# A change to a kernel

A Trainium2 kernel in raw Bass. Each change is traced through the code before it is run; then its result is given, and at the end why.

## The inputs

From the reference program:

~~~python
kernel_name = 'mk_seq_preln_d1_jaxref_r4_aff5db'
_drawn_inputs = setup_inputs
def setup_inputs(seed: int=0):
    np.random.seed(seed)
    _w = jnp.asarray
    def _L0_attn_setup():
        import jax, jax.numpy as jnp
        import numpy as np
        WINDOW = 16
        B, S, E, H = (2, 512, 256, 16)
        HD = E // H
        def _blocked_mask(seq_len: int) -> jnp.ndarray:
            i = jnp.arange(seq_len)[:, None]
            j = jnp.arange(seq_len)[None, :]
            return (j <= i) & (j >= i - WINDOW)
        key = jax.random.key(seed)
        k1, k2, k3, k4, k5, k6 = jax.random.split(key, 6)
        input_embeddings = jax.random.normal(k1, (B, S, E), dtype=jnp.float32)
        token_ids = jax.random.randint(k2, (B, S), 0, 8000, dtype=jnp.int64)
        in_proj_weight = jax.random.normal(k3, (3 * E, E), dtype=jnp.float32) * 0.02
        in_proj_bias = jax.random.normal(k4, (3 * E,), dtype=jnp.float32) * 0.02
        out_proj_weight = jax.random.normal(k5, (E, E), dtype=jnp.float32) * 0.02
        out_proj_bias = jax.random.normal(k6, (E,), dtype=jnp.float32) * 0.02
        return {'input_embeddings': input_embeddings, 'token_ids': token_ids, 'in_proj_weight': in_proj_weight, 'in_proj_bias': in_proj_bias, 'out_proj_weight': out_proj_weight, 'out_proj_bias': out_proj_bias}
    _L0_attn_in = _L0_attn_setup()
    def _L0_ffn_setup():
        import jax, jax.numpy as jnp
        import numpy as np
        D_MODEL = 256
        key = jax.random.key(seed)
        k_x, k_w, k_a1, k_a2 = jax.random.split(key, 4)
        x = jax.random.normal(k_x, (4, 512, D_MODEL), dtype=jnp.float32)
        weight = jax.random.normal(k_w, (D_MODEL, D_MODEL), dtype=jnp.float32) * 0.02
        aux_weight1 = jax.random.normal(k_a1, (D_MODEL, D_MODEL), dtype=jnp.float32) * 0.02
        aux_weight2 = jax.random.normal(k_a2, (D_MODEL, D_MODEL), dtype=jnp.float32) * 0.02
        bias = jnp.zeros((D_MODEL,), dtype=jnp.float32)
        return {'x': x, 'weight': weight, 'aux_weight1': aux_weight1, 'aux_weight2': aux_weight2, 'bias': bias}
    _L0_ffn_in = _L0_ffn_setup()
    _d = {'L0_attn_input_embeddings': _L0_attn_in['input_embeddings'], 'L0_attn_token_ids': _L0_attn_in['token_ids'], 'L0_attn_in_proj_weight': _L0_attn_in['in_proj_weight'], 'L0_attn_in_proj_bias': _L0_attn_in['in_proj_bias'], 'L0_attn_out_proj_weight': _L0_attn_in['out_proj_weight'], 'L0_attn_out_proj_bias': _L0_attn_in['out_proj_bias'], 'L0_ffn_weight': _L0_ffn_in['weight'], 'L0_ffn_aux_weight1': _L0_ffn_in['aux_weight1'], 'L0_ffn_aux_weight2': _L0_ffn_in['aux_weight2'], 'L0_ffn_bias': _L0_ffn_in['bias']}
    _x0 = _d['L0_attn_input_embeddings']
    _d['L0_attn_input_embeddings'] = jax.random.normal(jax.random.fold_in(jax.random.key(seed), 1), (4, 2048, 256), dtype=_x0.dtype)
    del _x0
    return _d
def setup_inputs(seed=0):
    import zlib
    import numpy as np
    out = dict(_drawn_inputs(seed))
    spreads = {'L0_ffn_bias': (0.0, 2.0)}
    factors = {'L0_attn_in_proj_weight': 8.0,
     'L0_attn_in_proj_bias': 8.0,
     'L0_attn_out_proj_weight': 8.0,
     'L0_attn_out_proj_bias': 12.593,
     'L0_ffn_weight': 8.0,
     'L0_ffn_aux_weight1': 8.0,
     'L0_ffn_aux_weight2': 8.0}
    for name, (base, spread) in spreads.items():
        noise = np.random.default_rng([zlib.crc32(name.encode()), seed]).standard_normal(out[name].shape)
        drawn = base * np.exp(spread * noise) if base else spread * noise
        out[name] = jnp.asarray(drawn.astype(out[name].dtype))
    for name, factor in factors.items():
        out[name] = (out[name] * factor).astype(out[name].dtype)
    return out
~~~

## The kernel

This version passes the check below. Parts that the changes do not touch are left out, as marked.

~~~python
from collections import namedtuple
from contextlib import ExitStack
from itertools import count
import concourse.bass as bass
from concourse import mybir
F32 = mybir.dt.float32
BF16 = mybir.dt.bfloat16
F16 = mybir.dt.float16
I32 = mybir.dt.int32
ALU = mybir.AluOpType
ACT = mybir.ActivationFunctionType
AX = mybir.AxisListType
P = 128
BATCH, SEQ, EMB, HEADS = 4, 2048, 256, 16
# ... lines 15 to 25 left out
PARTS = 3
Q_ROWS = (0, 0, 1, 0, 2, 1)
K_ROWS = (0, 1, 0, 2, 0, 1)
DOT = len(Q_ROWS) * HD
CONTRACT = DOT + PARTS
FAST_Q = (0, 0, 1)
FAST_K = (0, 1, 0)
FAST_DOT = len(FAST_Q) * HD
FAST_ROWS = FAST_DOT + 1
HALF_P = P // 2
PASS_HEADS = HEADS // HALVES
QUADS = PASS_HEADS // 2
KEYS = HALF_P
KBLOCKS = SEQ // KEYS
KPC = CHUNK // KEYS
V_COLS = HD + 1
V_ROW = HALVES * HG * V_COLS
V_SIZE = KBLOCKS * V_ROW + 2 * HD
RING = 6
STEP = HALVES * KBLOCKS
LAG = 4
TURN_AT = (8, 9, 10, 11)
QK_AT = ((13, 14, 15, 16), (18, 19, 20, 21), (33, 34, 35, 37), (39, 40, 41, 42))
FOLD_AT = (56, 60)
Y_AT = ((23, 24, 25, 26), (28, 29, 30, 31))
V_AT = ((44, 45, 46, 47), (51, 52, 53, 54))
LATE = 2
LATE_V_AT = (((0, 0, 1, 1), (3, 3, 5, 6)), ((8, 9, 10, 11), (13, 14, 15, 16)))
FIRST_TURN_AT = (18, 19, 20, 21)
FIRST_QK_AT = ((23, 24, 25, 26), (28, 29, 30, 31)) + QK_AT[2:]
NORM_AT = 49
F_TURN_AT = {True: (56, 57, 58, 59), False: (41, 42, 43, 44)}
F_AT = {True: ((61, 62, 63, 64), (66, 67, 69, 70)), False: ((47, 48, 49, 50), (52, 53, 54, 55))}
SQUASH_AT = {True: 73, False: 58}
TANH_EDGE = 7.90531110763549805
# ... lines 61 to 67 stand in the diff
STORE_AT = (45, 46, 48, 49)
RESULT_AT = 40
SCALE_UP = 1024.0
GUARD_K = 4096.0
GUARD_Q = SCALE_UP * SCALE_UP / GUARD_K
HEADROOM = 32.0
NORM2_LIMIT = 3600.0
BOUND2_LIMIT = 57600.0
BAND = P + WINDOW
FAST_BAND = KEYS + WINDOW
LEAST_SUM = 1e-26
SUM_FLOOR = 1e-30
MARGIN = 1.02
NEG = -3.0e38
TAIL = NCH - 1
Part = namedtuple("Part", "sync pool vector scalar tensor")
def carry(eng, passed):
    eng.sem_inc(passed, 1)
def bass_preln_layer(nc, x, w_qkv_t, b_qk, b_v, b_v_sides, w_o_t, b_o, w1_t, a1_t, a2, b_f, out):
    q_parts = nc.dram_tensor("q_parts", (PAIRS, 2, P, SEQ), F16, kind="Internal").ap()
    k_parts = nc.dram_tensor("k_parts", (PAIRS, 2, P, SEQ), F16, kind="Internal").ap()
    guard_keys = nc.dram_tensor("guard_keys", (1, HEADS // 2, SEQ), F16, kind="Internal").ap()
    row_inverse = nc.dram_tensor("row_inverse", (HEADS, CHUNK), F32, kind="Internal").ap()
    q_exact = nc.dram_tensor("q_exact", (PAIRS, PARTS, P, SEQ), BF16, kind="Internal").ap()
    k_exact = nc.dram_tensor("k_exact", (PAIRS, PARTS, P, SEQ), BF16, kind="Internal").ap()
    row_guards = nc.dram_tensor("row_guards", (PAIRS, PARTS, HEADS // HALVES, SEQ), BF16, kind="Internal").ap()
    v_ones = nc.dram_tensor("v_ones", (PAIRS, 2, P, KBS, HG * 2 * HD), F32, kind="Internal").ap()
    context = nc.dram_tensor("context", (PAIRS, P, SEQ), F32, kind="Internal").ap()
    with ExitStack() as ctx:
        def sb(name, shape, dt=F32):
            return ctx.enter_context(nc.sbuf_tensor(name, shape, dt))
        def sem(name):
            return ctx.enter_context(nc.semaphore(name))
        keep = {
            "ident": sb("ident", [P, P]),
# ... lines 103 to 158 left out
def first_batch(nc, keep, lay, x, w_qkv_t, b_qk, b_v_sides, q_parts, k_parts, guard_keys):
    with ExitStack() as ctx:
        def sb(name, shape, dt=F32):
            return ctx.enter_context(nc.sbuf_tensor(name, shape, dt))
# ... lines 163 to 258 left out
        def _(pool):
# ... lines 260 to 265 left out
            def rsqrt(c):
                pool.wait_ge(stats_done, c + 1)
                pool.tensor_tensor(var_eps[:], mean_var[:, :, 1], keep["eps"][:], ALU.add).then_inc(pool_step, 1)
                pool.wait_ge(pool_step, next(pool_steps))
                pool.tensor_tensor(rstd[:], var_eps[:], keep["minus_half"][:], ALU.pow).then_inc(rstd_done, 1)
            def set_ones(buffer, done):
                columns = lay["vs"][buffer][:, 0:KBLOCKS * V_ROW].rearrange("p (n d) -> p n d", d=V_COLS)
                pool.memset(columns[:, :, HD:V_COLS], 1.0).then_inc(cleared, 1)
                pool.memset(lay["vs"][buffer][:, KBLOCKS * V_ROW:], 1.0).then_inc(cleared, 1)
# ... lines 275 to 306 left out
            pool.tensor_tensor(product[:], qk_max[:, 0:1], qk_max[:, 1:2], ALU.mult).then_inc(pool_step, 1)
            pool.wait_ge(pool_step, next(pool_steps))
# ... lines 309 to 312 left out
            pool.wait_ge(pool_step, next(pool_steps))
            pool.tensor_scalar(shift[:], bound[:], -MARGIN * GUARD_Q, HEADROOM * GUARD_Q, ALU.mult,
                               ALU.add).then_inc(shift_done, 1)
        @block.vector
        def _(dve):
# ... lines 318 to 327 left out
            def normalise_b(c):
# ... lines 329 to 331 left out
                for t in range(TPC):
                    last = dve.tensor_scalar(xn[:, t], xin[:, c, t], mean_var[:, t, 0:1], rstd[:, t:t + 1],
                                             ALU.subtract, ALU.mult)
                last.then_inc(xn_done, 1)
            def split(c, j):
                par = c % 2
                dve.wait_ge(qk_copied, c * 4 + j + 1)
                dve.tensor_scalar(parts[:, par, j, 0], qk_f[:, j], SCALE_UP, None, ALU.mult).then_inc(high_done, 1)
                dve.wait_ge(high_done, c * 4 + j + 1)
                dve.scalar_tensor_tensor(out=parts[:, par, j, 1], in0=qk_f[:, j], scalar=SCALE_UP,
                                         in1=parts[:, par, j, 0], op0=ALU.mult, op1=ALU.subtract).then_inc(low_done, 1)
# ... lines 343 to 356 left out
            def take_v(c):
# ... lines 358 to 360 left out
                for k in range(KPC // 4):
                    dve.wait_ge(v_ready, (c - LATE) * 2 + k + 1)
                    at = (c * KPC + k * 4) * V_ROW
                    dve.tensor_tensor(
                        vs[:, at:at + 4 * V_ROW].rearrange("p (k n d) -> p k n d", k=4, d=V_COLS)[:, :, :, 0:HD],
                        ps_v[:, k * 4:k * 4 + 4].rearrange("p k (n d) -> p k n d", d=HD),
                        keep["bias_v"][:].rearrange("p (n d) -> p n d", d=HD).unsqueeze(1).to_broadcast(
                            [P, 4, HALVES * HG, HD]), ALU.add).then_inc(v_copied, 1)
# ... lines 369 to 385 left out
            dve.tensor_scalar(guard[:], keep["zeros"][:], shift[:], None, ALU.add).then_inc(guard_done, 1)
# ... lines 387 to 479 left out
                for half in range(2):
                    project_v(c, half)
def key_order(qc):
    return [(KPC * qc + 2 * KPC + i) % KBLOCKS for i in range(KBLOCKS)]
def masked_columns(qc, kb):
    at = kb * KEYS - qc * CHUNK
    lo, hi = max(at, 0), min(at + FAST_BAND, CHUNK)
    return (lo, hi - lo, lo - at) if lo < hi else None
def stream(nc, keep, lay, x, w_o_t, b_o, b_f, w1_t, a1_t, a2, q_parts, k_parts, row_inverse, out):
    with ExitStack() as ctx:
        def sb(name, shape, dt=F32):
            return ctx.enter_context(nc.sbuf_tensor(name, shape, dt))
        def bank(name, shape):
            return ctx.enter_context(nc.psum_tensor(name, shape, F32))
        def sem(name):
            return ctx.enter_context(nc.semaphore(name))
        ident, w_qkv, bias_qk, head_of = keep["ident"], keep["w_qkv"], keep["bias_qk"], keep["head_of"]
        qs, ks = lay["qs"], lay["ks"]
        probs = sb("probs", [P, RING, HG, CHUNK])
        raw = sb("raw", [P, 2, CHUNK])
        ctx_in = sb("ctx_in", [P, HALVES, CHUNK])
        inverse = sb("inverse", [P, HALVES, CHUNK])
        sums = sb("sums", [P, 64])
        sums_floor = sb("sums_floor", [P, 64])
        sums_inv = sb("sums_inv", [P, 64])
        sums_fine = sb("sums_fine", [P, 64])
        xin = sb("s_xin", [P, TPC, EMB])
        xt = sb("s_xt", [P, HALVES, CHUNK])
        qk_f = sb("s_qk_f", [P, 2, CHUNK])
        squares = sb("s_squares", [P, 4, CHUNK], BF16)
        parts = sb("s_parts", [P, 4, 2, CHUNK], F16)
        x2s = [tile[:].rearrange("p (t e) -> p t e", e=EMB) for tile in lay["shared"]]
        late_xt = [tile[:].rearrange("p (k t) -> p k t", k=HALVES) for tile in lay["shared"]]
        f_xn = sb("s_f_xn", [P, TPC, EMB])
        f_xt = sb("s_f_xt", [P, HALVES, CHUNK])
# ... lines 515 to 521 stand in the diff
        rstd = sb("s_rstd", [P, TPC])
        f_stats = sb("s_f_stats", [P, TPC, 6])
        f_mean_var = sb("s_f_mean_var", [P, TPC, 2])
        f_var_eps = sb("s_f_var_eps", [P, TPC])
        f_rstd = sb("s_f_rstd", [P, TPC])
        qk_sq = sb("s_qk_sq", [HEADS, 2, CPB])
        qk_max = sb("s_qk_max", [HEADS, 2])
        product = sb("s_product", [HEADS, 1])
        bound = sb("s_bound", [HEADS, 1])
        shift = sb("s_shift", [HEADS, 1])
        guard = lay["guard"]
        fine = sb("s_fine", [P, 1])
        bad = sb("s_bad", [P, 1])
        any_bad = sb("s_any_bad", [P, 1])
        over = sb("s_over", [HEADS, 3, BATCH])
        over_any = sb("s_over_any", [HEADS, 1])
        scores = bank("scores", [P, HG, CHUNK])
        outs = bank("outs", [P, 2, CHUNK])
        spare = [bank("spare0", [P, CHUNK]), bank("spare1", [P, CHUNK])]
        dve_step = sem("dve_step")
        dve_steps = count(1)
        pool_step = sem("pool_step")
        pool_steps = count(1)
        scored = sem("scored")
        exped = sem("exped")
        masked = sem("masked")
        summed = sem("summed")
        out_free = sem("out_free")
        ctx_moved = sem("ctx_moved")
        sums_in = sem("sums_in")
        inverted = sem("inverted")
        checked = sem("checked")
        inverse_out = sem("inverse_out")
        fine_set = sem("fine_set")
        inverse_in = sem("inverse_in")
# ... lines 557 to 595 left out
        pre_done = sem("s_pre_done")
        under_done = sem("under_done")
        under_inverted = sem("under_inverted")
        squash_done = sem("s_squash_done")
# ... lines 600 to 604 left out
        a1t, a2s, w1t, a12 = f_xn[:, 0:2], f_xn[:, 2:4], pre[:, 0:2], pre[:, 2:4]
# ... lines 606 to 631 left out
        def _(sp):
# ... lines 633 to 675 left out
            def store_result(c, t, u):
                sp.wait_ge(result_done, c + 1)
                at_unit(u)
                sp.dma_start(out_tiles[c][:, t], pre[:, t]).then_inc(stored, 16)
# ... lines 680 to 738 left out
            for t in range(TPC):
                sp.wait_ge(result_done, TAIL + t + 1)
                sp.dma_start(out_tiles[NCH - 1][:, t], pre[:, t]).then_inc(stored, 16)
            sp.wait_ge(stored, NCH * TPC * 16)
        @block.gpsimd
        def _(pool):
            bias = keep["bias_o"][:].unsqueeze(1).to_broadcast([P, TPC, EMB])
            def rsqrt(step):
                pool.wait_ge(stats_done, step + 1)
                pool.tensor_tensor(var_eps[:], mean_var[:, :, 1], keep["eps"][:], ALU.add).then_inc(pool_step, 1)
                pool.wait_ge(pool_step, next(pool_steps))
                pool.tensor_tensor(rstd[:], var_eps[:], keep["minus_half"][:], ALU.pow).then_inc(rstd_done, 1)
            def add_bias(c):
                if c == 0:
                    pool.wait_ge(rest_in, 3 * 16)
                pool.wait_ge(x2_in, (c + 1) * TPC * 16)
                pool.tensor_tensor(x2s[c % 2], x2s[c % 2], bias, ALU.add).then_inc(biased, 1)
            def square(step, j):
                pool.wait_ge(qk_copied, step * 4 + j + 1)
                if step:
                    pool.wait_ge(norms_ready, step)
                pool.tensor_tensor(squares[:, j], qk_f[:, j % 2], qk_f[:, j % 2], ALU.mult).then_inc(squared, 1)
            def f_rsqrt(c):
                pool.wait_ge(f_stats_done, c + 1)
                pool.tensor_tensor(f_var_eps[:], f_mean_var[:, :, 1], keep["eps"][:], ALU.add).then_inc(pool_step, 1)
                pool.wait_ge(pool_step, next(pool_steps))
                pool.tensor_tensor(f_rstd[:], f_var_eps[:], keep["minus_half"][:], ALU.pow).then_inc(f_rstd_done, 1)
            def guard_of(b):
                pool.wait_ge(max_done, 2 * b + 2)
                pool.tensor_tensor(product[:], qk_max[:, 0:1], qk_max[:, 1:2], ALU.mult).then_inc(pool_step, 1)
                pool.wait_ge(pool_step, next(pool_steps))
                pool.tensor_copy(keep["worst"][:, 0:2, b + 1], qk_max[:]).then_inc(worst_done, 1)
                pool.tensor_copy(keep["worst"][:, 2:3, b + 1], product[:]).then_inc(worst_done, 1)
                pool.tensor_tensor(bound[:], product[:], keep["half_power"][:], ALU.pow).then_inc(pool_step, 1)
                pool.wait_ge(pool_step, next(pool_steps))
                if b:
                    pool.wait_ge(guard_done, b)
                pool.tensor_scalar(shift[:], bound[:], -MARGIN * GUARD_Q, HEADROOM * GUARD_Q, ALU.mult,
                                   ALU.add).then_inc(shift_done, 1)
# ... lines 778 to 786 stand in the diff
                for term in TANH_UNDER[2:]:
                    finished(pool.tensor_tensor(under[:], under[:], t_square[:], ALU.mult))
                    last = pool.tensor_scalar(under[:], under[:], term, 1.0, ALU.add, ALU.mult)
                    if term == TANH_UNDER[-1]:
                        last.then_inc(under_done, 1)
                    else:
                        finished(last)
                finished(pool.tensor_scalar(t_over[:], t_square[:], TANH_OVER[0], TANH_OVER[1], ALU.mult, ALU.add))
                for term in TANH_OVER[2:]:
# ... lines 796 to 827 stand in the diff
                    if step % CPB == CPB - 1:
                        guard_of(step // CPB)
            add_bias(NCH - 1)
            pool.wait_ge(fine_ready, 3)
            pool.partition_all_reduce(any_bad[:], bad[:], P, bass.bass_isa.ReduceOp.max).then_inc(all_bad, 1)
            for t in range(TPC):
                column = slice(t, t + 1)
                pool.wait_ge(f_stats_done, TAIL + t + 1)
                pool.tensor_tensor(f_var_eps[:, column], f_mean_var[:, t, 1:2], keep["eps"][:, column], ALU.add
                                   ).then_inc(pool_step, 1)
                pool.wait_ge(pool_step, next(pool_steps))
                pool.tensor_tensor(f_rstd[:, column], f_var_eps[:, column], keep["minus_half"][:, column], ALU.pow
                                   ).then_inc(f_rstd_done, 1)
        @block.vector
        def _(dve):
            def mask(u):
                _, qc, _, _, kb = unit(u)
                lo, cols, at = masked_columns(qc, kb)
                dve.wait_ge(exped, 2 * u + 2)
                tiles = probs[:, u % RING, :, lo:lo + cols]
                keep_row = keep["allowed"][:, at:at + cols].unsqueeze(1).to_broadcast([P, HG, cols])
                dve.tensor_tensor(tiles, tiles, keep_row, ALU.mult).then_inc(masked, 1)
            def evacuate(step, hg):
                n = step * HALVES + hg
                dve.wait_ge(summed, (n + 1) * KBLOCKS)
                if n:
                    dve.wait_ge(ctx_moved, n * 128)
                    dve.wait_ge(sums_in, n * 32)
                dve.tensor_copy(raw[:, 0], outs[:, 0])
                dve.tensor_copy(raw[:, 1], outs[:, 1]).then_inc(out_free, 1)
            def invert(c, hg):
                n = c * HALVES + hg
                rows = slice(hg * HALF_P, (hg + 1) * HALF_P)
                dve.wait_ge(sums_in, n * 32 + 32)
                dve.tensor_scalar(sums_floor[rows], sums[rows], SUM_FLOOR, None, ALU.max).then_inc(dve_step, 1)
# ... lines 863 to 865 left out
                dve.scalar_tensor_tensor(out=sums_fine[rows], in0=sums[rows], scalar=LEAST_SUM, in1=sums_fine[rows],
                                         op0=ALU.is_ge, op1=ALU.mult).then_inc(checked, 1)
                dve.wait_ge(dve_step, next(dve_steps))
                if c:
                    dve.wait_ge(inverse_out, (n - 1) * 16)
                dve.reciprocal(sums_inv[rows], sums_floor[rows]).then_inc(inverted, 1)
            def scale_context(c, half):
                dve.wait_ge(ctx_moved, (c * HALVES + half + 1) * 128)
                dve.wait_ge(inverse_in, (c * HALVES + half + 1) * 16)
                dve.tensor_tensor(ctx_in[:, half], ctx_in[:, half], inverse[:, half], ALU.mult).then_inc(ctx_scaled, 1)
# ... lines 876 to 886 left out
            def normalise(step, pair):
                dve.wait_ge(stats_done, step + 1)
                dve.wait_ge(rstd_done, step + 1)
                for t in (2 * pair, 2 * pair + 1):
                    last = dve.tensor_scalar(xin[:, t], xin[:, t], mean_var[:, t, 0:1], rstd[:, t:t + 1],
                                             ALU.subtract, ALU.mult)
                last.then_inc(xn_done, 1)
            def copy_turned(step):
                dve.wait_ge(turned, step + 1)
                dve.wait_ge(v_ready, (step + LATE) * 2)
                for part in range(2):
                    dve.tensor_copy(xt[:].rearrange("p k (t r i) -> p r k t i", r=2, i=HALF_P)[:, part],
                                    spare[part][:].rearrange("p (k t i) -> p k t i", k=HALVES, t=TPC)
                                    ).then_inc(turn_copied, 1)
            def take_qk(step, j):
# ... lines 902 to 907 left out
                dve.tensor_scalar(qk_f[:, j % 2], spare[0][:], scale, bias_qk[:, j:j + 1], ALU.mult, ALU.add
                                  ).then_inc(dve_step, 1)
                dve.wait_ge(dve_step, next(dve_steps))
                dve.scalar_tensor_tensor(out=qk_f[:, j % 2], in0=spare[1][:], scalar=scale, in1=qk_f[:, j % 2],
                                         op0=ALU.mult, op1=ALU.add).then_inc(qk_copied, 1)
# ... lines 913 to 915 left out
                dve.tensor_scalar(parts[:, j, 0], qk_f[:, j % 2], SCALE_UP, None, ALU.mult).then_inc(high_done, 1)
            def split_low(step, j):
                dve.wait_ge(high_done, step * 4 + j + 1)
                dve.scalar_tensor_tensor(out=parts[:, j, 1], in0=qk_f[:, j % 2], scalar=SCALE_UP, in1=parts[:, j, 0],
                                         op0=ALU.mult, op1=ALU.subtract).then_inc(low_done, 1)
            def take_v(step, half):
# ... lines 922 to 926 left out
                columns = lay["vs"][b % 2][:, at:at + 4 * V_ROW].rearrange(
                    "p (k n d) -> p k n d", k=4, d=V_COLS)[:, :, :, 0:HD]
                dve.tensor_tensor(
                    columns, spare[0][:].rearrange("p (k n d) -> p k n d", k=4, d=HD),
                    keep["bias_v"][:].rearrange("p (n d) -> p n d", d=HD).unsqueeze(1).to_broadcast(
                        [P, 4, HALVES * HG, HD]), ALU.add).then_inc(dve_step, 1)
                dve.wait_ge(dve_step, next(dve_steps))
                dve.tensor_tensor(columns, columns, spare[1][:].rearrange("p (k n d) -> p k n d", k=4, d=HD),
                                  ALU.add).then_inc(v_copied, 1)
            def take_norms(step):
# ... lines 937 to 941 left out
                dve.tensor_copy(both, spare[0][0:HALF_P]).then_inc(dve_step, 1)
                dve.wait_ge(dve_step, next(dve_steps))
                dve.tensor_tensor(both, both, spare[1][0:HALF_P], ALU.add).then_inc(dve_step, 1)
                dve.wait_ge(dve_step, next(dve_steps))
# ... lines 946 to 954 left out
            def write_guard(b):
# ... lines 956 to 958 left out
                dve.tensor_scalar(guard[:], keep["zeros"][:], shift[:], None, ALU.add).then_inc(guard_done, 1)
            def add_attention(c, pair):
# ... lines 961 to 963 left out
                dve.tensor_tensor(tiles, tiles, spare[0][:].rearrange("p (t e) -> p t e", t=2), ALU.add
                                  ).then_inc(dve_step, 1)
                dve.wait_ge(dve_step, next(dve_steps))
                dve.tensor_tensor(tiles, tiles, spare[1][:].rearrange("p (t e) -> p t e", t=2), ALU.add
# ... lines 968 to 970 left out
                for t in (2 * pair, 2 * pair + 1):
                    dve.bn_stats(f_stats[:, t], x2s[c % 2][:, t]).then_inc(f_stats_step, 1)
            def f_mean_variance(c):
                dve.wait_ge(f_stats_step, c * TPC + TPC)
                if c:
                    dve.wait_ge(f_rstd_done, c)
                for t in range(TPC):
                    last = dve.bn_aggr(f_mean_var[:, t], f_stats[:, t])
                last.then_inc(f_stats_done, 1)
            def f_normalise(c, pair):
                dve.wait_ge(f_stats_done, c + 1)
                dve.wait_ge(f_rstd_done, c + 1)
                if c:
                    dve.wait_ge(f_turned, c)
                for t in (2 * pair, 2 * pair + 1):
                    last = dve.tensor_scalar(f_xn[:, t], x2s[c % 2][:, t], f_mean_var[:, t, 0:1], f_rstd[:, t:t + 1],
                                             ALU.subtract, ALU.mult)
                last.then_inc(f_xn_done, 1)
            def f_copy_turned(c):
                dve.wait_ge(f_turned, c + 1)
                if c:
                    dve.wait_ge(f_ready, c * 2)
                for part in range(2):
                    dve.tensor_copy(f_xt[:].rearrange("p k (t r i) -> p r k t i", r=2, i=HALF_P)[:, part],
                                    spare[part][:].rearrange("p (k t i) -> p k t i", k=HALVES, t=TPC)
                                    ).then_inc(f_turn_copied, 1)
            def add_f_bias(c, pair):
                dve.wait_ge(f_ready, c * 2 + pair + 1)
                if c == 0:
                    dve.wait_ge(rest_in, 3 * 16)
                else:
                    dve.wait_ge(stored, c * TPC * 16)
                tiles = pre[:, 2 * pair:2 * pair + 2]
                dve.tensor_tensor(tiles, spare[0][:].rearrange("p (t e) -> p t e", t=2),
                                  keep["bias_f"][:].unsqueeze(1).to_broadcast([P, 2, EMB]), ALU.add).then_inc(dve_step, 1)
# ... lines 1006 to 1015 stand in the diff
            def run_step(step):
                projects = step < PROJECTED
                f = step - 1
                finishes = f >= 0
                for r in range(STEP):
                    seen = step * STEP + r - 2
                    if seen >= 0 and MASKS_BEFORE[seen + 1] > MASKS_BEFORE[seen]:
                        mask(seen)
                    for c, at, beside in finishing(step, r):
                        if at == F_TURN_AT[beside][-1] + 1:
                            f_copy_turned(c)
                        for pair in range(2):
                            if at == F_AT[beside][pair][-1] + 1:
                                add_f_bias(c, pair)
# ... lines 1030 to 1038 stand in the diff
                        evacuate(f, 1)
                    if r == KBLOCKS + LAG:
                        evacuate(step, 0)
                    if r == KBLOCKS + LAG + 5:
                        invert(step, 0)
                    if r == KBLOCKS + LAG + 10:
                        scale_context(step, 0)
                    if projects:
                        if r == 0:
                            statistics(step)
                        if r == 1:
                            mean_variance(step)
                        if r in (5, 6):
                            normalise(step, (5, 6).index(r))
                        turn_at, qk_at = placed(step)
                        if r == turn_at[-1] + 1:
                            copy_turned(step)
                        for j in range(4):
                            if r == qk_at[j][-1] + 1:
                                take_qk(step, j)
                            if r == qk_at[j][-1] + 2:
                                split_low(step, j)
                        for late in range(LATE):
                            for half in range(2):
                                if step == 0 and r == LATE_V_AT[late][half][-1] + 1:
                                    take_v(late - LATE, half)
                        for half in range(2):
                            if r == V_AT[half][-1] + 1:
                                take_v(step, half)
                        if r == NORM_AT + 1:
                            take_norms(step)
                            if step % CPB == CPB - 1:
                                take_maxima(step // CPB)
                        if r == NORM_AT + 4 and step % CPB == CPB - 1:
                            write_guard(step // CPB)
# ... lines 1074 to 1103 left out
            dve.tensor_scalar(bad[:], fine[:], -1.0, 1.0, ALU.mult, ALU.add).then_inc(fine_ready, 1)
# ... lines 1105 to 1114 left out
            def tail_add(t):
# ... lines 1116 to 1119 left out
                dve.tensor_tensor(x2[:, t], x2[:, t], scores[:, t, 0:EMB], ALU.add).then_inc(x2_done, 1)
# ... lines 1121 to 1124 left out
            def tail_normalise(t):
# ... lines 1126 to 1129 left out
                dve.tensor_scalar(f_xn[:, t], x2[:, t], f_mean_var[:, t, 0:1], f_rstd[:, t:t + 1],
                                  ALU.subtract, ALU.mult).then_inc(f_xn_done, 1)
            def tail_bias(t):
# ... lines 1133 to 1135 left out
                dve.tensor_tensor(pre[:, t], scores[:, t, EMB:], keep["bias_f"][:], ALU.add).then_inc(pre_done, 1)
            def tail_sum(t):
                dve.wait_ge(squash_done, TAIL + t + 1)
                dve.tensor_tensor(pre[:, t], pre[:, t], x2[:, t], ALU.add).then_inc(result_done, 1)
# ... lines 1140 to 1158 left out
        def _(act):
            def squash(c):
                act.wait_ge(pre_done, c * 2 + 2)
                act.activation(pre[:], pre[:], ACT.Tanh).then_inc(squash_done, 1)
# ... lines 1163 to 1180 left out
            def tail_squash(t):
                act.wait_ge(pre_done, 2 * TAIL + t + 1)
                act.activation(pre[:, t], pre[:, t], ACT.Tanh).then_inc(squash_done, 1)
# ... lines 1184 to 1198 left out
        def _(pe):
            def score(u, slot):
# ... lines 1201 to 1205 left out
                for quarter in range(4):
                    side, part = divmod(quarter, 2)
                    group = hg * QUADS + side * 2 + slot
                    cols = slice(quarter * 32, quarter * 32 + 32)
                    keys = slice(kb * KEYS + part * 32, kb * KEYS + part * 32 + 32)
# ... lines 1211 to 1248 left out
            def turned_tiles(tiles, pair, k):
                for t in (2 * pair, 2 * pair + 1):
                    for c in range(4):
                        for part in range(2):
                            rows = slice(part * HALF_P, part * HALF_P + HALF_P)
                            at = (k * TPC + t) * HALF_P
                            last = pe.matmul(spare[part][32 * c:32 * c + 32, at:at + HALF_P],
# ... lines 1256 to 1258 left out
            def product(at, weights, moving, k):
                for c in range(4):
                    for part in range(2):
                        rows = slice(part * HALF_P, part * HALF_P + HALF_P)
                        last = pe.matmul(spare[part][32 * c:32 * c + 32, at:at + EMB], weights(rows, c), moving[rows],
                                         start=(k == 0), stop=(k == HALVES - 1))
                return last
            def turn(step, i):
                if i == 0:
# ... lines 1268 to 1272 left out
                    if step > 1:
                        pe.wait_ge(pre_done, step * 2 - 2)
# ... lines 1275 to 1277 left out
            def project_qk(step, j, i):
                n, k = divmod(i, HALVES)
                if i == 0:
                    if j == 0:
                        pe.wait_ge(turn_copied, step * 2 + 2)
                    elif j == 2 and step:
# ... lines 1284 to 1290 left out
            def project_v(step, half, i):
                tokens = late_xt[step + LATE] if step < 0 else xt
                if i == 0:
# ... lines 1294 to 1296 left out
                    elif half == 0:
# ... lines 1298 to 1301 left out
                for k in range(HALVES):
                    for c in range(4):
                        side, part_keys = divmod(c, 2)
                        keys = slice(kb * KEYS + part_keys * 32, kb * KEYS + part_keys * 32 + 32)
                        for part in range(2):
                            rows = slice(part * HALF_P, part * HALF_P + HALF_P)
                            last = pe.matmul(spare[part][32 * c:32 * c + 32, i * P:(i + 1) * P], tokens[rows, k, keys],
# ... lines 1309 to 1312 left out
            def sum_squares(step):
                pe.wait_ge(squared, step * 4 + 4)
                pe.wait_ge(v_copied, (step + LATE) * 2 + 1)
                for k in range(HALVES):
                    for w in range(2):
                        for part in range(2):
                            rows = slice(part * HALF_P, part * HALF_P + HALF_P)
                            last = pe.matmul(spare[part][32 * w:32 * w + 32], head_of[rows, k], squares[rows, 2 * w + k],
                                             start=(k == 0), stop=(k == HALVES - 1))
                last.then_inc(norms_ready, 1)
            def project_out(c, pair, i):
                half, k = divmod(i, HALVES)
                t = 2 * pair + half
                if i == 0:
                    if pair:
                        pe.wait_ge(x2_done, c * 2 + 1)
                    else:
# ... lines 1330 to 1334 left out
                        else:
                            pe.wait_ge(pre_done, c * 2)
# ... lines 1337 to 1350 left out
            def project_f(c, pair, i):
                half, k = divmod(i, HALVES)
                t = 2 * pair + half
                if i == 0:
                    if pair:
                        pe.wait_ge(pre_done, c * 2 + 1)
# ... lines 1357 to 1362 left out
            def run_step(step):
# ... lines 1364 to 1366 left out
                for r in range(STEP):
# ... lines 1368 to 1375 left out
                    if projects:
# ... lines 1377 to 1382 left out
                        if r in turn_at:
                            turn(step, turn_at.index(r))
                        for j in range(4):
                            if r in qk_at[j]:
                                project_qk(step, j, qk_at[j].index(r))
                        for half in range(2):
                            if r in V_AT[half]:
                                project_v(step, half, V_AT[half].index(r))
                        if r == NORM_AT:
                            sum_squares(step)
                    if step == 0 and r in FOLD_AT:
                        fold_ffn(FOLD_AT.index(r))
                    for pair in range(2):
                        if finishes and r in Y_AT[pair]:
                            project_out(f, pair, Y_AT[pair].index(r))
                    for c, at, beside in finishing(step, r):
                        if at in F_TURN_AT[beside]:
                            f_turn(c, F_TURN_AT[beside].index(at))
                        for pair in range(2):
                            if at in F_AT[beside][pair]:
                                project_f(c, pair, F_AT[beside][pair].index(at))
# ... lines 1404 to 1413 left out
            def tail_turn(t):
                pe.wait_ge(f_xn_done, 2 * TAIL + t + 1)
                if t == 0:
                    pe.wait_ge(pre_done, (NCH - 1) * 2)
# ... lines 1418 to 1446 left out
def exact_project(nc, sems, passed, banks, keep, x, b_v, q_exact, k_exact, v_ones):
    with ExitStack() as ctx:
        def sb(name, shape, dt=F32):
            return ctx.enter_context(nc.sbuf_tensor(name, shape, dt))
# ... lines 1451 to 1508 left out
        def project_pool(pool):
            pool.memset(vaug[:], 1.0).then_inc(ones_set, 1)
            pool.wait_ge(ones_set, 1)
            with pool.Fori(0, NCH) as c:
                pool.wait_ge(stats_done, c + 1)
                pool.tensor_tensor(var_eps[:], mean_var[:, :, 1], keep["eps"][:], ALU.add).then_inc(eps_added, 1)
                pool.wait_ge(eps_added, c + 1)
                pool.tensor_tensor(rstd[:], var_eps[:], keep["minus_half"][:], ALU.pow).then_inc(rstd_done, 1)
        def project_vector(dve):
            dve.wait_ge(bias_in, 16)
            dve.wait_ge(ones_set, 1)
            with dve.Fori(0, NCH) as c:
# ... lines 1521 to 1530 left out
                for t in range(TPC):
                    last = dve.tensor_scalar(xn[:, t], xin[:, t], mean_var[:, t, 0:1], rstd[:, t:t + 1],
                                             ALU.subtract, ALU.mult)
# ... lines 1534 to 1543 left out
                for half in range(HALVES):
                    for side in range(2):
# ... lines 1546 to 1548 left out
                        dve.tensor_tensor(
                            vaug[:, half * 2 + side, :, :, 0:HD],
                            ps_v[:, :, at:at + HG * HD].rearrange("p t (h d) -> p t h d", h=HG),
                            bias_v[:, natural:natural + HG * HD].rearrange("p (h d) -> p h d", h=HG).unsqueeze(
                                1).to_broadcast([P, TPC, HG, HD]), ALU.add).then_inc(v_copied, 1)
# ... lines 1554 to 1584 left out
def exact_attend(nc, sems, passed, banks, keep, q_exact, k_exact, row_guards, v_ones, context):
    with ExitStack() as ctx:
        def sb(name, shape, dt=F32):
            return ctx.enter_context(nc.sbuf_tensor(name, shape, dt))
# ... lines 1589 to 1635 left out
        def attend_pool(pool):
# ... lines 1637 to 1644 left out
            pool.tensor_scalar(blocked[:], blocked[:], 1.0, -NEG, ALU.subtract, ALU.mult).then_inc(blocked_set, 1)
        def attend_sync(sp):
            def body(n, par, g):
                def rows_of(parts_dram, part):
                    return parts_dram[bass.ds(n, 1), part, par * 64:par * 64 + 64].rearrange(
# ... lines 1650 to 1723 left out
        def attend_vector(dve):
# ... lines 1725 to 1728 left out
            def body(n, par, g):
                for row in range(ROWS):
# ... lines 1731 to 1735 left out
                    dve.tensor_tensor(band, band, blocked[:, at:BAND], ALU.add).then_inc(row_blocked, 1)
# ... lines 1737 to 1742 left out
                dve.tensor_scalar(guard_f[:], outs[0:ROWS, 0:P], -1.0, None, ALU.mult).then_inc(guard_step, 1)
# ... lines 1744 to 1752 left out
                for qc in range(CPB):
# ... lines 1754 to 1758 left out
                    dve.reciprocal(sums[:], sums[:]).then_inc(inverted, 1)
                    dve.wait_ge(inverted, s + 1)
                    dve.wait_ge(ctx_out, s * (HG * 16))
                    dve.tensor_tensor(ctx_t[:], outs[:], sums[:], ALU.mult).then_inc(evacuated, 1)
            groups(dve, body)
    return Part(attend_sync, attend_pool, attend_vector, attend_scalar, attend_tensor)
def exact_finish(nc, sems, passed, banks, keep, x, context, out):
    with ExitStack() as ctx:
        def sb(name, shape, dt=F32):
            return ctx.enter_context(nc.sbuf_tensor(name, shape, dt))
# ... lines 1769 to 1780 left out
        pre = sb("pre", [P, TPC, EMB])
# ... lines 1782 to 1798 left out
        pre_done = sem("pre_done")
        squash_done = sem("squash_done")
# ... lines 1801 to 1839 left out
        def finish_pool(pool):
            bias = keep["bias_o"][:].unsqueeze(1).to_broadcast([P, TPC, EMB])
            def add_bias(c, b, cc):
                pool.wait_ge(data_in[cc], b * 32 + 32)
                pool.tensor_tensor(x2[:, cc], xin[:, cc], bias, ALU.add).then_inc(biased, 1)
            def rsqrt(c, b, cc):
                pool.wait_ge(stats_done, c + 1)
                pool.tensor_tensor(var_eps[:], mean_var[:, :, 1], keep["eps"][:], ALU.add).then_inc(eps_added, 1)
# ... lines 1848 to 1861 left out
        def finish_vector(dve):
            def add_attention(c, b, cc):
                dve.wait_ge(biased, c + 1)
                for t in range(TPC):
                    dve.wait_ge(y_ready, c * TPC + 2 * (t // 2) + 2)
                    dve.tensor_tensor(x2[:, cc, t], ps_y[:, cc % 2, t], x2[:, cc, t], ALU.add).then_inc(x2_done, 1)
# ... lines 1868 to 1875 left out
            def normalise(c, b, cc):
# ... lines 1877 to 1879 left out
                for t in range(TPC):
                    last = dve.tensor_scalar(xn[:, t], x2[:, cc, t], mean_var[:, t, 0:1], rstd[:, t:t + 1],
                                             ALU.subtract, ALU.mult)
                last.then_inc(xn_done, 1)
            def step(c, b, cc):
# ... lines 1885 to 1888 left out
                dve.wait_ge(squash_done, c)
                for t in range(TPC):
                    dve.wait_ge(f_ready, c * TPC + 2 * (t // 2) + 2)
                    dve.tensor_tensor(pre[:, t], ps_f[:, t], keep["bias_f"][:], ALU.add).then_inc(pre_done, 1)
                dve.wait_ge(squash_done, c + 1)
                dve.wait_ge(stored[cc % 2], b * 32 + cc // 2 * 16)
                dve.tensor_tensor(result[:, cc % 2], x2[:, cc], squashed[:], ALU.add).then_inc(result_done, 1)
# ... lines 1896 to 1899 left out
        def finish_scalar(act):
            def step(c, b, cc):
# ... lines 1902 to 1905 left out
                act.wait_ge(pre_done, c * TPC + TPC)
                act.wait_ge(result_done, c)
                act.activation(squashed[:], pre[:], ACT.Tanh).then_inc(squash_done, 1)
            over_chunks(act, step)
        def finish_tensor(pe):
# ... lines 1911 to 1919 left out
            def step(c, b, cc):
# ... lines 1921 to 1931 left out
                pe.wait_ge(pre_done, c * TPC)
# ... lines 1933 to 2031 left out
~~~

## The check

Each version is built for the chip and then run in the instruction-level simulator with its race detector on. The run must end, and the outputs must be finite and agree with the reference within bounds. A version can fail by a data race, a semaphore race, a deadlock, NaN or inf, wrong values, a read of memory that it has not written, or a refusal by the build. The simulator fills memory that was never written with NaN and refuses most reads of bytes that still belong to an earlier tile. The race detector takes semaphore waits and drains, with what follows from them, as order. Queue order serves between TensorE's matmuls and transposes, except in the row-tile case below; on another engine it does not order a compute instruction's write after an earlier compute instruction's read, whatever the distance. It also counts as data races, when nothing orders them, two engines on one PSUM bank and 32-partition quadrant, reads included; two matmuls from different row tiles of one tiling mode into one bank and quadrant; and two Pool instructions in which different Q7 cores both read or both write the same 16 partitions, the cores being counted from each operand's start partition. A wait on an engine's compute instruction covers its earlier compute instructions. Most reads of SBUF or PSUM bytes last written under another tensor's name are refused, padding included.

## Change 1, to the kernel above

~~~diff
--- before.py
+++ after.py
@@ -61,7 +61,8 @@
 TANH_OVER = (-2.76076847742355e-16, 2.00018790482477e-13, -8.60467152213735e-11, 5.12229709037114e-08,
              1.48572235717979e-05, 6.37261928875436e-04, 4.89352455891786e-03)
 TANH_UNDER = (1.19825839466702e-06, 1.18534705686654e-04, 2.26843463243900e-03, 4.89352518554385e-03)
-INVERT_AT = ((15, 16, 19, 20), (29, 30, 34, 35))
+INVERT_AT = (26, 30, 31, 35)
+OWN_TANH_AT = (8, 10, 11, 13, 14, 15, 16, 20, 21, 24, 25, 29)
 X2_LOAD_AT = 11
 X_LOAD_AT = 16
 LATE_X_LOAD_AT = 25
@@ -515,7 +516,10 @@
         pre = sb("s_pre", [P, TPC, EMB])
         t_square = sb("t_square", [P, 2, EMB])
         t_over = sb("t_over", [P, 2, EMB])
-        t_under = [sb("t_under0", [P, 2, EMB]), sb("t_under1", [P, 2, EMB])]
+        t_under = sb("t_under", [P, 2, EMB])
+        d_square = sb("d_square", [P, 2, EMB])
+        d_over = sb("d_over", [P, 2, EMB])
+        d_under = sb("d_under", [P, 2, EMB])
         stats = sb("s_stats", [P, TPC, 6])
         mean_var = sb("s_mean_var", [P, TPC, 2])
         var_eps = sb("s_var_eps", [P, TPC])
@@ -778,9 +782,9 @@
             def finished(op):
                 op.then_inc(pool_step, 1)
                 pool.wait_ge(pool_step, next(pool_steps))
-            def tanh_fraction(c, pair):
-                at, under = pre[:, 2 * pair:2 * pair + 2], t_under[pair]
-                pool.wait_ge(pre_done, c * 2 + pair + 1)
+            def tanh_fraction(c):
+                at, under = pre[:, 0:2], t_under
+                pool.wait_ge(pre_done, c * 2 + 1)
                 finished(pool.tensor_scalar(at, at, TANH_EDGE, -TANH_EDGE, ALU.min, ALU.max))
                 finished(pool.tensor_tensor(t_square[:], at, at, ALU.mult))
                 finished(pool.tensor_scalar(under[:], t_square[:], TANH_UNDER[0], TANH_UNDER[1], ALU.mult, ALU.add))
@@ -796,32 +800,24 @@
                     finished(pool.tensor_tensor(t_over[:], t_over[:], t_square[:], ALU.mult))
                     finished(pool.tensor_scalar(t_over[:], t_over[:], term, 1.0, ALU.add, ALU.mult))
                 finished(pool.tensor_tensor(at, at, t_over[:], ALU.mult))
-            def tanh_quotient(c, pair):
-                at = pre[:, 2 * pair:2 * pair + 2]
-                pool.wait_ge(under_inverted, (c * 2 + pair + 1) * 4)
-                last = pool.tensor_tensor(at, at, t_under[pair][:], ALU.mult)
-                if pair:
-                    last.then_inc(squash_done, 1)
-                else:
-                    finished(last)
+            def tanh_quotient(c):
+                pool.wait_ge(under_inverted, c + 1)
+                pool.tensor_tensor(pre[:, 0:2], pre[:, 0:2], t_under[:], ALU.mult).then_inc(squash_done, 1)
             for step in range(NCH):
                 projects = step < PROJECTED
                 if projects:
                     rsqrt(step)
                 if step > 1:
-                    tanh_fraction(step - 2, 0)
+                    tanh_fraction(step - 2)
                 if step:
                     add_bias(step - 1)
                 if step > 1:
-                    tanh_fraction(step - 2, 1)
-                    tanh_quotient(step - 2, 0)
+                    tanh_quotient(step - 2)
                 if projects:
                     square(step, 0)
                     square(step, 1)
                 if step:
                     f_rsqrt(step - 1)
-                if step > 1:
-                    tanh_quotient(step - 2, 1)
                 if projects:
                     square(step, 2)
                     square(step, 3)
@@ -1006,10 +1002,45 @@
                 dve.wait_ge(dve_step, next(dve_steps))
                 dve.tensor_tensor(tiles, tiles, spare[1][:].rearrange("p (t e) -> p t e", t=2), ALU.add
                                   ).then_inc(pre_done, 1)
-            def invert_under(c, pair, quarter):
-                dve.wait_ge(under_done, c * 2 + pair + 1)
-                columns = t_under[pair][:].rearrange("p t e -> p (t e)")[:, quarter * P:(quarter + 1) * P]
-                dve.reciprocal(columns, columns).then_inc(under_inverted, 1)
+            def quarter_of(buffer, quarter):
+                return buffer[:].rearrange("p t e -> p (t e)")[:, quarter * P:(quarter + 1) * P]
+            def invert_under(c, quarter):
+                dve.wait_ge(under_done, c + 1)
+                columns = quarter_of(t_under, quarter)
+                if quarter == 3:
+                    dve.reciprocal(columns, columns).then_inc(under_inverted, 1)
+                else:
+                    dve.reciprocal(columns, columns)
+            def settled(op):
+                op.then_inc(dve_step, 1)
+                dve.wait_ge(dve_step, next(dve_steps))
+            def own_tanh(part):
+                at = pre[:, 2:4]
+                if part == 0:
+                    settled(dve.tensor_scalar(at, at, TANH_EDGE, -TANH_EDGE, ALU.min, ALU.max))
+                    settled(dve.tensor_tensor(d_square[:], at, at, ALU.mult))
+                elif part == 1:
+                    settled(dve.tensor_scalar(d_under[:], d_square[:], TANH_UNDER[0], TANH_UNDER[1], ALU.mult, ALU.add))
+                    settled(dve.tensor_tensor(d_under[:], d_under[:], d_square[:], ALU.mult))
+                elif part == 2:
+                    settled(dve.scalar_tensor_tensor(d_under[:], d_under[:], TANH_UNDER[2], d_square[:], ALU.add, ALU.mult))
+                    settled(dve.tensor_scalar(d_under[:], d_under[:], TANH_UNDER[3], 1.0, ALU.add, ALU.mult))
+                elif part == 3:
+                    settled(dve.tensor_scalar(d_over[:], d_square[:], TANH_OVER[0], TANH_OVER[1], ALU.mult, ALU.add))
+                    settled(dve.tensor_tensor(d_over[:], d_over[:], d_square[:], ALU.mult))
+                elif part == 4:
+                    settled(dve.scalar_tensor_tensor(d_over[:], d_over[:], TANH_OVER[2], d_square[:], ALU.add, ALU.mult))
+                    settled(dve.scalar_tensor_tensor(d_over[:], d_over[:], TANH_OVER[3], d_square[:], ALU.add, ALU.mult))
+                elif part == 5:
+                    settled(dve.scalar_tensor_tensor(d_over[:], d_over[:], TANH_OVER[4], d_square[:], ALU.add, ALU.mult))
+                    settled(dve.scalar_tensor_tensor(d_over[:], d_over[:], TANH_OVER[5], d_square[:], ALU.add, ALU.mult))
+                elif part == 6:
+                    settled(dve.scalar_tensor_tensor(at, d_over[:], TANH_OVER[6], at, ALU.add, ALU.mult))
+                elif part == 11:
+                    settled(dve.tensor_tensor(at, at, d_under[:], ALU.mult))
+                else:
+                    columns = quarter_of(d_under, part - 7)
+                    settled(dve.reciprocal(columns, columns))
             def add_squashed(c):
                 dve.wait_ge(squash_done, c + 1)
                 dve.tensor_tensor(pre[:], pre[:], x2s[c % 2], ALU.add).then_inc(result_done, 1)
@@ -1030,9 +1061,10 @@
                         if c == TAIL - 1 and at == SQUASH_AT[beside] + 2:
                             add_squashed(c)
                     if step > 1:
-                        for pair in range(2):
-                            if r in INVERT_AT[pair]:
-                                invert_under(step - 2, pair, INVERT_AT[pair].index(r))
+                        if r in INVERT_AT:
+                            invert_under(step - 2, INVERT_AT.index(r))
+                        if r in OWN_TANH_AT:
+                            own_tanh(OWN_TANH_AT.index(r))
                         if r == RESULT_AT:
                             add_squashed(step - 2)
                     if finishes and r == LAG:
~~~

### Trace

1. The hunks in order.
 - Constants: `INVERT_AT` becomes one tuple (26, 30, 31, 35). `OWN_TANH_AT` is new, with 12 slots from 8 to 29.
 - SBUF: the two `t_under` buffers become one, and `d_square`, `d_over` and `d_under` are added.
 - Pool `tanh_fraction(c)`: works on `pre[:, 0:2]` only and waits `pre_done` at c*2+1.
 - Pool `tanh_quotient(c)` and its loop: one quotient per chunk, waiting `under_inverted` at c+1 and incrementing `squash_done`. The pair 1 calls go.
 - DVE: `invert_under(c, quarter)`, and the new `settled` and `own_tanh(part)` on `pre[:, 2:4]`, counted by `dve_step`.
 - DVE `run_step`: calls the inversions at four r and `own_tanh` at twelve r.

2. Constants. SEQ is 2048 and KEYS is 64, so KBLOCKS is 32. With HALVES 2, STEP is 64. Twelve slots map to parts 0 to 11: parts 0 to 6 are polynomial work, 7 to 10 take quarters 0 to 3 of `d_under`, and 11 multiplies. The last is at r=29, before `RESULT_AT = 40`.

3. Space. Each [P, 2, 256] F32 tile takes 2048 bytes per partition. One goes and three come, so growth is 4096 bytes. The total cannot be formed, because allocations such as those of `lay` and `keep` are left out.

4. Does `under_done` still count correctly? `tanh_fraction` runs once per chunk and increments at the last TANH_UNDER term. For c=0, 1, 13 the values are 1, 2, 14, and DVE waits `under_done, c + 1`. Closed.

5. `under_inverted` now rises once per chunk, on quarter 3. Pool waits c+1. The three earlier quarters have no increment, but a wait on an instruction covers that engine's earlier ones, and all four write disjoint 128-column ranges. Closed.

6. Is reuse of the single `t_under` safe between chunks? Pool's quotient for c=0 reads it and raises `squash_done` to 1. `add_squashed(0)` waits that and raises `result_done`; SP's `store_result` waits `result_done` and raises `stored`; `add_f_bias(1, 0)` waits `stored` at TPC*16; Pool's next fraction waits `pre_done` at 3. The write therefore follows the read through that chain.

7. Does `squash_done` keep its meaning? Pool gives one per chunk for c=0 to 13 (steps 2 to 15), so 14. ACT's `squash(c)` waits `c * 2 + 2` and works on the whole of `pre`; `add_squashed` in the finishing loop is reserved for `c == TAIL - 1`, chunk 14. That makes 15, and `tail_squash` follows. `add_squashed(c)` also reads `pre[:, 2:4]`, which Pool does not cover any more; part 11 is `settled` by a `dve_step` wait at r=29, before r=40. Closed.

8. Can DVE and Pool now wait on each other? At step 2 Pool runs rsqrt(2), the fraction of chunk 0, `add_bias(1)`, then the quotient, which needs DVE r=35. DVE at r=26 waits for the fraction, which is ahead of it on Pool and needs only `stats_done` (r=1) and `pre_done` 1. `add_bias(1)` is ahead of the quotient, so `add_attention`, placed after `Y_AT` (r=27 and 32), is not held by the quotient. `square(2, 0)` follows the quotient; the DVE work that reuses `qk_f[:, 0]` is `take_qk(step, 2)`, at r=38, after r=35. No cycle appears among the printed waits.

9. Are the new operands legal? Every `own_tanh` operand is SBUF F32 on VectorE, with full partitions. `scalar_tensor_tensor` is called positionally as out, in0, scalar, in1, op0, op1, the order in which the older calls name these arguments. The algebra matches Pool's: (x + term) * square for the middle terms, (x + last) * 1.0 for the denominator, (over + last) * at for the numerator. Each `d_` buffer is written whole before its first read. Closed.

10. Are the steps inside `own_tanh` ordered? Every operation goes through `settled`, which increments `dve_step` and waits `next(dve_steps)`. Increments and waits come in trace order on one engine, so each value means one instruction. The chain from the clamp onward is closed, including the in-place writes.

11. What orders part 0 itself after its producer? Part 0 reads and writes `pre[:, 2:4]`. The producer is `add_f_bias(c, 1)`, with `tiles = pre[:, 2 * pair:2 * pair + 2]`; its last line is `dve.tensor_tensor(tiles, tiles, spare[1]...).then_inc(pre_done, 1)`. It waits `dve_step` between its two adds, but nothing after the second. Pool's pair 0 has `pool.wait_ge(pre_done, c * 2 + 1)`. The removed pair 1 path waited `pre_done` at c*2+2; `own_tanh` has no such wait.

12. How far apart are they? `F_AT[True][1]` ends at 70, so the bias add runs at `at` 71. The body of `finishing` is left out, but 71 exceeds STEP-1 and can only fall in the following step, at r=7. PE's `turn`, at r=8, waits `pre_done` at `step * 2 - 2`, which is exactly chunk step-2 complete and fits this placing. `OWN_TANH_AT` begins at 8. For step 2 and c=0: bias add at r=7, clamp at r=8.

13. Does any DVE wait between them cover the bias add? At r=7 no printed call follows: `normalise` is at 5 and 6. At r=8 only `mask(seen)` could precede. `key_order` starts 16 blocks after the chunk's own first block, so masked blocks stand at i=15 to 23 of each half; `seen` is then unit 6 and has no mask. Even its `exped` wait would lead back to a score that PE issued about r=6, before PE's `pre_done` wait in `turn`. Lines 1074 to 1103 of `run_step` are left out, so an unseen wait at the end of r=7 cannot be wholly excluded, but nothing printed suggests one there.

14. Does queue order serve? The Trainium skill's VectorE page says the DRAIN after an operation does not make a same-engine read-after-write safe, and that consecutive operations have read stale data without a semaphore. Between compute instructions, the check takes queue order only for TensorE's matmuls and transposes, the row-tile case apart. The clamp thus reads, and overwrites, `pre[:, 2:4]` with no order after the write. Elsewhere the code does wait: `split_low` on `high_done`, `normalise` on `stats_done`.

15. Other chunks. Where `beside` is False, the bias add ends at r=56 of the step before, and many later `dve_step` waits, such as in `invert(step, 0)` and `add_f_bias`, may cover it. The True chunks, from the earliest on, meet the gap first.

16. Weighing. Counts, buffer reuse, operands and the cross-engine wait graph close. The one open access is the clamp in `own_tanh(0)`, adjacent to the DVE bias add that produced its input, with no wait on `pre_done`. It does not depend on timing. The unknown SBUF total and the unprinted lines leave some doubt. The forecast is a data race on `pre[:, 2:4]`, first at step 2, r=8.

Verdict before the run: it fails with a data race (chance of passing: 21 in 100).

### Result

The version failed with a data race.

~~~text
RaceCondition: Single-core race (core 0)
READ(s_pre) without proper synchronization with prior op WRITE(s_pre) which is DVE instruction #266, but this READ is only synchronized with DVE instructions through #265.
Prior Instruction I-3551 : DVE TensorTensor wait:S[dve_step]>=27 out=[dt.float32@s_pre_set+512:[[1024, 128], [1, 512]]] in=[dt.float32@s_pre_set+512:[[1024, 128], [1, 512]], dt.float32@spare1_set:[[512, 128], [1, 512]]] op=AluOpType.add  update:S[s_pre_done]++1
Current Instruction I-3552 : DVE TensorScalarPtr out=[dt.float32@s_pre_set+512:[[1024, 128], [1, 512]]] in=[dt.float32@s_pre_set+512:[[1024, 128], [1, 512]], 7.905311107635498, -7.905311107635498] op0=AluOpType.min reverse0=False op1=AluOpType.max reverse1=False apply_transpose=False is_tensor_scalar_addr=False is_scalar_tensor_tensor=False is_tensor_tensor_scan=False negate_second_output=False  update:S[dve_step]++1
~~~

## Trying a fix

Step 11 found this fault and step 12 its place. I-3551, DVE instruction #266, is the second add of `add_f_bias(0, 1)`, which raises only `s_pre_done`; I-3552 is the clamp of `own_tanh(0)` on the same bytes, ordered only through #265. The clamp needs a `pre_done` wait at chunk count times two.

~~~diff
--- before.py
+++ after.py
@@ -1015,7 +1015,8 @@
                 op.then_inc(dve_step, 1)
                 dve.wait_ge(dve_step, next(dve_steps))
-            def own_tanh(part):
+            def own_tanh(c, part):
                 at = pre[:, 2:4]
                 if part == 0:
+                    dve.wait_ge(pre_done, c * 2 + 2)
                     settled(dve.tensor_scalar(at, at, TANH_EDGE, -TANH_EDGE, ALU.min, ALU.max))
                     settled(dve.tensor_tensor(d_square[:], at, at, ALU.mult))
@@ -1065,5 +1066,5 @@
                             invert_under(step - 2, INVERT_AT.index(r))
                         if r in OWN_TANH_AT:
-                            own_tanh(OWN_TANH_AT.index(r))
+                            own_tanh(step - 2, OWN_TANH_AT.index(r))
                         if r == RESULT_AT:
                             add_squashed(step - 2)
~~~

`pre_done` rises twice per chunk, so `c * 2 + 2` names the second add of chunk c, traced on the same queue before the clamp; the wait orders it and cannot deadlock. Later parts are chained by `dve_step`. The run reached step 2, so the build and space hold. What remains is a hidden second fault, such as the reuse of `t_under` or a wait between Pool and DVE, which the trace found closed. Chance of passing: 85 in 100.

The patched version passed the check.

The pass confirms that the wait orders the clamp after its producer; the patched version was not run on a chip. It cures the fault, and keeps the split and every slot. It gives up only a start of the clamp before the add has completed. "`pre_done` rises twice per chunk" is false for the tail chunk, where `tail_bias` raises it once per t; `own_tanh` never takes that chunk. The printed lines show no other place to mend.

## Why change 1 failed

The rule is the check's: outside TensorE, adjacency in a queue does not order a read after a write. The Trainium skill's VectorE page says the same of the chip, where the DRAIN does not make a same-engine read-after-write safe. Before the change, Pool clamped these columns behind `pool.wait_ge(pre_done, c * 2 + pair + 1)`. The staleness measured there is in a scalar operand and in the tail of a tile read at once; this 512-element clamp was not run there.

The trace in hindsight. The forecast was right, and by the right cause. Step 11 decided it, and steps 12 to 14 supported it. Recounted: 70+1-64 gives r=7, and the clamp is at r=8.

Step 15's two examples are false, though the verdict does not rest on them. `invert(step, 0)` runs at r=41, and the `dve_step` waits of `add_f_bias` for the False chunks, at r=51 and 56, come before its last add, so neither example lies between that add at r=56 and the clamp at r=8 of the next step.

Step 12 rested on the unprinted body of `finishing`, and step 13 left open an unseen wait at the end of r=7. The consecutive instructions in the message settle that no such wait intervenes. Step 3's open SBUF total is settled by the passing run. So is step 8's question of a cycle, since the patched version keeps the same slots and ends.

To carry over. When work moves onto the engine that produces its input, check that the old cross-engine wait is kept or replaced by a wait or drain that covers the producer, because outside TensorE queue order alone does not order a read after a write.
